# A change to a kernel

A Trainium2 kernel in raw Bass. Each change is traced through the code before it is run; then its result is given, and at the end why.

## The inputs

From the reference program:

~~~python
kernel_name = 'mk_seq_postln_d1_jaxref_r4_0bc02e'
~~~

The reference program's inputs, by name, type and shape:

~~~text
L0_attn_x: float32 [2, 2048, 256]
L0_attn_Wq: float32 [1024, 256]
L0_attn_Wk: float32 [1024, 256]
L0_attn_Wv: float32 [1024, 256]
L0_attn_Wo: float32 [256, 1024]
L0_attn_Wg: float32 [16, 256]
L0_attn_Wb: float32 [16, 256]
L0_attn_cq_w: float32 [1024, 1, 4]
L0_attn_cq_b: float32 [1024]
L0_attn_ck_w: float32 [1024, 1, 4]
L0_attn_ck_b: float32 [1024]
L0_attn_cv_w: float32 [1024, 1, 4]
L0_attn_cv_b: float32 [1024]
L0_ffn_gate_w: float32 [64, 256]
L0_ffn_gate_b: float32 [64]
L0_ffn_w1: float32 [64, 176, 256]
L0_ffn_w2: float32 [64, 256, 176]
L0_ffn_w3: float32 [64, 176, 256]
L0_ffn_ws1: float32 [352, 256]
L0_ffn_ws2: float32 [256, 352]
L0_ffn_ws3: float32 [352, 256]
~~~

## The kernel

This version passes the check below. Parts that the changes do not touch are left out, as marked.

~~~python
from contextlib import ExitStack
import concourse.bass as bass
from concourse import mybir
F32 = mybir.dt.float32
I32 = mybir.dt.int32
U32 = mybir.dt.uint32
ALU = mybir.AluOpType
ACT = mybir.ActivationFunctionType
AX = mybir.AxisListType
NB, T, D = 2, 2048, 256
H, HD = 16, 64
NPAIR = H // 2
NT = T // 128
NTOK = NB * T
NTILE = NB * NT
C = 64
TAPS = 4
E, K, CAP, I = 64, 6, 128, 176
SI = 2 * I
NSLOT = E * CAP
EPS = 1e-5
NEG = -1e30
BIG = 3e38
C_ID, C_INCL, C_SUF, C_MASK, C_STRICT, C_ONES, C_FLAG, C_TOK, C_EBASE, C_OFF, C_EYE, C_LATER, C_END = (
    0, 128, 256, 384, 448, 576, 704, 720, 721, 785, 849, 1105, 1122)
def view(t, offset, *dims, parts=None):
    row = t[:, :].ap[0][0] if len(t.shape) == 2 else t[tuple([slice(None)] * len(t.shape))].ap[0][0]
    first, count = parts or (0, t.shape[0])
    return bass.AP(t, first * row + offset, [[row, count], *[list(d) for d in dims]])
LATENCY = 0.3
ENGINES = ("pe", "dve", "act", "pool", "sp")
COST = {"pe": 0.107, "dve": 0.34, "act": 0.27, "pool": 0.65, "sp": 0.1, "gather": 1.04}
class Queue:
    BEFORE = 2
    def __init__(self, nc, ctx, tag, tiles, split):
        self.split = split
        self.nc, self.ctx, self.tag, self.U = nc, ctx, tag, tiles
        self.lists, self.names, self.sems, self.per = {}, {}, {}, {}
        self.gpsimd_dmas, self.found = set(), None
        self.waits = ctx.enter_context(nc.semaphore(f"{tag}_waits"))
    def sem(self, key):
        if key not in self.sems:
            self.sems[key] = self.ctx.enter_context(self.nc.semaphore(f"{self.tag}_{key}"))
            self.per[key] = 0
        return self.sems[key]
    def before(self, key):
        return 0 if key in self.gpsimd_dmas else self.BEFORE
    def op(self, stream, slot, tile, eng, name, fn, after=(), cost=None, dma=False):
        key = f"{name}{tile % self.U}" if dma else f"{stream}_{eng}"
        self.sem(key)
        if dma and eng == "pool":
            self.gpsimd_dmas.add(key)
        inc = 16 if dma else 1
        self.per[key] += inc
        self.lists.setdefault((stream, slot), []).append(
            (eng, fn, tile, tuple(after), key, inc, cost or COST["gather" if dma and eng == "pool" else eng], name))
        if name:
            self.names[(name, tile % self.U)] = (key, self.per[key], tile)
    def order(self, streams):
        if self.found:
            return self.found
        finished = {}
        free = dict.fromkeys(ENGINES, 0.0)
        for body in range(4):
            order = {eng: [] for eng in ENGINES}
            self.begins = max(free.values())
            lines = {(s, eng): [] for eng in ENGINES for s in streams}
            for slot in range(self.U):
                for s in streams:
                    for x in self.lists.get((s, slot), []):
                        lines[s, x[0]].append(x)
            while any(lines.values()):
                best = None
                for rank, s in enumerate(streams):
                    for eng in ENGINES:
                        if not lines[s, eng]:
                            continue
                        x = lines[s, eng][0]
                        tile = x[2] + body * self.U
                        start = free[eng]
                        for ref in x[3]:
                            name, _, back = ref.partition("-")
                            wanted = tile - int(back or 0)
                            at = self.names[name, wanted % self.U][2]
                            if wanted >= at:
                                start = max(start, finished.get((name, wanted), 1e9))
                        if best is None or (start, rank) < best[:2]:
                            best = (start, rank, s, eng, x)
# ... lines 89 to 94 left out
                if name:
                    finished[name, x[2] + body * self.U] = start + x[6] + (2.5 if x[5] == 16 else LATENCY)
        self.found, self.period = order, max(free.values()) - self.begins
        return order
    def emit(self, eng, handle, streams, c, keep=lambda tile: True):
        waited = {}
        for fn, tile, after, key, inc, *_ in self.order(streams)[eng]:
            if keep(tile):
                needs = {}
                for ref in after:
# ... lines 105 to 113 left out
                    if least > waited.get(sem_key, 0):
                        needs[sem_key] = waited[sem_key] = least
                values = [(sem_key, c.body * self.per[sem_key] + least) for sem_key, least in needs.items()]
                for sem_key, value in values:
                    handle.wait_ge(self.sems[sem_key], value)
# ... lines 119 to 124 left out
class Place:
    def __init__(self, pair, group, groups):
        self.pair, self.group = pair, group
        self.body = pair * groups + group
def gates_phase(nc, a, s):
    sem = s.sem
    with ExitStack() as own:
        gz = own.enter_context(nc.sbuf_tensor("gz", [128, NTILE, 32], F32))
        ga = own.enter_context(nc.sbuf_tensor("ga", [128, NTILE * 32], F32))
        ge = own.enter_context(nc.sbuf_tensor("ge", [128, NTILE * 32], F32))
        wgb = own.enter_context(nc.sbuf_tensor("wgb", [128, 2, 32], F32))
        xs = [own.enter_context(nc.sbuf_tensor(f"xs{i}", [128, 2, 512], F32)) for i in range(2)]
        rows = own.enter_context(nc.sbuf_tensor("rows", [128, 4, 128], F32))
        erows = own.enter_context(nc.sbuf_tensor("erows", [128, 4, 128], F32))
        pz = [own.enter_context(nc.psum_tensor(f"pz{i}", [128, 512], F32)) for i in range(2)]
        pg = own.enter_context(nc.psum_tensor("pg", [128, 512], F32))
        ps = own.enter_context(nc.psum_tensor("ps", [128, 512], F32))
        pr = own.enter_context(nc.psum_tensor("pr", [128, 512], F32))
# ... lines 143 to 148 left out
        def _(sp):
            sp.dma_start(s.const[:, :], a["const"]).then_inc(d_c, 16)
            sp.dma_start(wgb[:, :, :], a["wgb"]).then_inc(d_w, 16)
            with sp.Fori(0, 4) as q:
                for i in range(2):
                    sp.wait_ge(mm, q * 16 + 8 + 8 * i)
                    sp.dma_start(xs[i][:, :, :], a["xt"][:, :, bass.ds((q * 2 + i) * 512, 512)]).then_inc(d_x[i], 16)
            sp.dma_start(s.xt[:, :, :, :], a["xt"].rearrange("p c (b t) -> p c b t", b=NB)).then_inc(d_xt, 16)
            sp.wait_ge(dve, 8)
            sp.wait_ge(act, 4)
            for k in range(4):
                b, j = k // 2, k % 2 * 8
                sp.dma_start(bass.AP(s.gi_rows, j * NPAIR * 512 + b * 256, [[512, 8 * NPAIR], [128, 2], [1, 128]]),
                             rows[:, k, :]).then_inc(out, 16)
                sp.dma_start(bass.AP(s.eg_rows, j * NPAIR * 512 + b * 128, [[512, 8 * NPAIR], [256, 2], [1, 128]]),
                             erows[:, k, :]).then_inc(out, 16)
            sp.wait_ge(out, 128)
            sp.wait_ge(d_xt, 16)
        @block.tensor
        def _(pe):
            pe.wait_ge(d_c, 16)
            pe.wait_ge(d_w, 16)
            pe.sem_inc(mm, 16)
            with pe.Fori(0, 4) as q:
                for i in range(2):
                    pe.wait_ge(d_x[i], q * 16 + 16)
                    pe.wait_ge(ev, q * 2 + 1 + i)
                    for t in range(4):
                        for c in range(2):
                            pe.matmul(pz[i][:, t * 32:t * 32 + 32], xs[i][:, c, t * 128:t * 128 + 128], wgb[:, c, :],
                                      start=(c == 0), stop=(c == 1)).then_inc(mm, 1)
            g = view(gz, 0, (32, NTILE), (1, H))
            pe.wait_ge(dve, 3)
            pe.matmul(pg[:, :], s.const[:, C_INCL:C_INCL + 128], g, start=True, stop=True).then_inc(tr, 1)
            pe.matmul(ps[:, :], s.const[:, C_SUF:C_SUF + 128], g, start=True, stop=True).then_inc(tr, 1)
            pe.wait_ge(dve, 4)
            for k in range(4):
                pe.transpose(pr[:, k * 128:k * 128 + 128], ga[:, k * 128:k * 128 + 128],
                             s.const[:, C_ID:C_ID + 128]).then_inc(tr, 1)
        @block.vector
        def _(ve):
            ve.sem_inc(ev, 2)
            with ve.Fori(0, 4) as q:
                for i in range(2):
                    ve.wait_ge(mm, q * 16 + 24 + 8 * i)
                    ve.tensor_copy(gz[:, bass.ds((q * 2 + i) * 4, 4), :],
                                   pz[i][:, 0:128].rearrange("p (t g) -> p t g", t=4)).then_inc(ev, 1)
            z = view(gz, 0, (1, NTILE * 32))
            ve.wait_ge(ev, 10)
            ve.tensor_scalar(ga[:, :], z, -1.0, None, ALU.mult).then_inc(dve, 1)
            ve.wait_ge(dve, 1)
            ve.tensor_tensor(ga[:, :], ga[:, :], z, ALU.max).then_inc(dve, 1)
            ve.wait_ge(act, 2)
            ve.scalar_tensor_tensor(z, z, 0.0, ge[:, :], ALU.min, ALU.subtract).then_inc(dve, 1)
            ve.wait_ge(tr, 1)
            gi = ga[:, 0:NTILE * H]
            ve.tensor_copy(gi, pg[:, :]).then_inc(dve, 1)
            lb = view(gz, H, (32, NTILE), (1, H))
            ve.wait_ge(dve, 4)
            ve.tensor_tensor(s.cs[:, :, :], lb, view(ga, 0, (H, NTILE), (1, H)), ALU.subtract).then_inc(dve, 1)
            ve.wait_ge(tr, 2)
            ve.tensor_tensor(s.kd[:, :, :], lb, ps[:, :].rearrange("p (t h) -> p t h", h=H), ALU.add).then_inc(dve, 1)
            ve.wait_ge(tr, 6)
            ve.tensor_copy(view(rows, 0, (1, 512)), pr[:, :]).then_inc(dve, 1)
            ve.memset(s.minus_half[:, :], -0.5).then_inc(dve, 1)
        @block.scalar
        def _(ac):
            ac.wait_ge(dve, 2)
            ac.activation(ge[:, :], ga[:, :], ACT.Exp, scale=-1.0).then_inc(act, 1)
            ac.wait_ge(act, 1)
            ac.activation(ge[:, :], ge[:, :], ACT.Ln, bias=1.0).then_inc(act, 1)
            ac.wait_ge(dve, 6)
            ac.activation(s.kd[:, :, :], s.kd[:, :, :], ACT.Exp).then_inc(act, 1)
            ac.wait_ge(dve, 7)
            ac.activation(view(erows, 0, (1, 512)), view(rows, 0, (1, 512)), ACT.Exp).then_inc(act, 1)
class Memory:
    pass
def softless_rstd(op, name, dst, mv, eps, minus_half, after):
    op("pool", f"{name}_eps", lambda e, c: e.tensor_scalar(dst[:, :], mv[:, 1:2], EPS, None, ALU.add), after, .3)
    op("pool", name, lambda e, c: e.tensor_tensor(dst[:, :], dst[:, :], minus_half[:, :], ALU.pow), (f"{name}_eps",), .3)
def loops(nc, own, Q, streams, outer, inner, finish=None):
    block = own.enter_context(nc.Block())
    def program(eng):
        def _(handle):
            with handle.Fori(0, outer) as i:
                with handle.Fori(0, inner) as j:
                    Q.emit(eng, handle, streams, Place(i, j, inner))
            Q.emit(eng, handle, streams, Place(outer, 0, inner), keep=lambda tile: tile < 0)
            if finish:
                finish(eng, handle)
        return _
    for eng, on in (("pe", block.tensor), ("dve", block.vector), ("act", block.scalar),
                    ("pool", block.gpsimd), ("sp", block.sync)):
        on(program(eng))
def stores_done(Q, bodies, *names):
    def finish(eng, handle):
        if eng == "sp":
            for name in names:
                for k in range(Q.U):
                    key = f"{name}{k}"
                    late = Q.per[key] if Q.names[(name, k)][2] < 0 else 0
                    handle.wait_ge(Q.sems[key], (bodies + Q.before(key)) * Q.per[key] + late)
    return finish
def start_queue(nc, Q, fills, more=lambda ve, sem, done: done, loads=()):
    with ExitStack() as own:
        filled = own.enter_context(nc.semaphore(f"{Q.tag}_filled"))
        loaded = own.enter_context(nc.semaphore(f"{Q.tag}_loaded"))
        block = own.enter_context(nc.Block())
        @block.sync
        def _(sp):
            for dst, src in loads:
                sp.dma_start(dst, src).then_inc(loaded, 16)
            if loads:
                sp.wait_ge(loaded, 16 * len(loads))
        @block.vector
        def _(ve):
            for dst, value in fills:
                ve.memset(dst, value).then_inc(filled, 1)
            ve.wait_ge(filled, len(fills))
            ve.wait_ge(filled, more(ve, filled, len(fills)))
            for key, per in Q.per.items():
                if Q.before(key):
                    ve.sem_inc(Q.sems[key], Q.before(key) * per)
U = 8
LAG_K, LAG_B, LAG_C = 1, 6, 7
SUB = 16
BLOCK = SUB * C + SUB
MATRIX = C // SUB * BLOCK
PER_GROUP = 4 * 2 * MATRIX
def half(i):
    return (64 * i, 64)
def delta_phase(nc, a, s):
    with ExitStack() as own:
        def sb(name, cols):
            return own.enter_context(nc.sbuf_tensor(f"delta_{name}", [128, cols], F32))
        def many(name, cols):
            return [sb(f"{name}{i}", cols) for i in range(U)]
        BH = 4 * C
# ... lines 287 to 313 left out
        S = sb("S", NB * C)
        def bank(n, banks=1):
            return own.enter_context(nc.psum_tensor(f"delta_{n}", [128, 512 * banks], F32))
# ... lines 317 to 319 left out
        Q = Queue(nc, own, "dl", U, ("pe", "pool", "sp"))
        ident = s.const[:, C_ID:C_ID + 128]
        QKV = ((1, "k"), (2, "v"), (0, "q"))
        def projected(m):
            return p_b[:, 0:256] if m == 0 else p_a[:, 256 * (m - 1):256 * m]
        for k in range(U):
            def op(eng, name, fn, after=(), cost=None, k=k, **kw):
                Q.op("A", k, k, eng, name, fn, after, cost, **kw)
            last = (f"-{U}",)
            if k == 0:
# ... lines 330 to 366 left out
            for tap in (2, 1, 0):
                for m, n in QKV:
                    ym = view(y, m * 256, (128, NB), (1, 128))
                    to = view(kq[k % 2], 256, (128, NB), (1, 128)) if (n, tap) == ("q", 0) else ym
                    op("dve", f"conv_{n}{tap}", lambda e, c, m=m, tap=tap, ym=ym, to=to: e.scalar_tensor_tensor(
                        to, view(hist, m * 262 + tap, (131, NB), (1, 128)),
                        cw[:, m * 5 + tap:m * 5 + tap + 1], ym, ALU.mult, ALU.add),
                        (f"hist_{n}", f"conv_{n}{tap + 1}") + (("ga1-2", "kqg-2") if (n, tap) == ("q", 0) else ()), .4)
            for m, n in QKV[:2]:
# ... lines 376 to 381 left out
            op("pool", "mask", lambda e, c, k=k: e.tensor_tensor(
                view(rm[k % 2], 0, (C, 4), (1, C)), view(rm[k % 2], 0, (C, 4), (1, C)),
                view(s.const, C_MASK, (0, 4), (1, C)), ALU.add), ("R",))
            op("pool", "arg", lambda e, c, k=k: e.tensor_tensor(
                view(rm[k % 2], 0, (2 * C, NB), (C, 2), (1, C)), view(rm[k % 2], 0, (2 * C, NB), (C, 2), (1, C)),
                view(s.cs, (c.group * U + k) * H + c.pair * 2, (NT * H, NB), (1, 2), (0, C)), ALU.add), ("mask",))
            op("act", "exp", lambda e, c, k=k: e.activation(
                view(ex[k % 2], 1, (C + 1, 4), (1, C)), view(rm[k % 2], 0, (C, 4), (1, C)), ACT.Exp),
# ... lines 390 to 393 left out
        for slot in range(U):
            tile = slot - LAG_K
            k = tile % U
            def op(eng, name, fn, after=(), cost=None, slot=slot, tile=tile, **kw):
                Q.op("K", slot, tile, eng, name, fn, after, cost, **kw)
            op("pool", "sq", lambda e, c, k=k: e.tensor_tensor(sq[:, :], kv[k][:, 0:256], kv[k][:, 0:256], ALU.mult),
               ("kv", "ss-1"))
            op("dve", "ss", lambda e, c: e.tensor_reduce(
                norm2[:, :], sq[:, :].rearrange("p (g d) -> p g d", d=HD), AX.X, ALU.add), ("sq", "rnorm-1"))
            op("pool", "clip", lambda e, c: e.tensor_scalar(norm2[:, :], norm2[:, :], 1e-24, None, ALU.max), ("ss",), .2)
            op("pool", "rnorm", lambda e, c: e.tensor_tensor(
# ... lines 405 to 438 left out
        for slot, tile in ((1, -1), (5, 3)):
            def op(eng, name, fn, after=(), cost=None, slot=slot, tile=tile, **kw):
                Q.op("I", slot, tile, eng, name, fn, after, cost, **kw)
            part = tile % U // 4
            op("sp", "BR", lambda e, c, part=part: e.dma_start(
# ... lines 444 to 460 left out
        for slot in range(U):
            tile = slot - LAG_B
            k = tile % U
            x = xd[k % 2]
            def op(eng, name, fn, after=(), cost=None, slot=slot, tile=tile):
                Q.op("B", slot, tile, eng, name, fn, after, cost)
            t = tile
            last = t // 4 * 4 + 3 - t
# ... lines 469 to 473 left out
            def products(name, dst, lhs, rhs, after):
                for g in range(4):
                    for ch in range(2):
                        op("pe", name if g + ch == 4 else None, lambda e, c, g=g, ch=ch: e.matmul(
                            view(dst, g * C, (1, C), parts=half(ch)), view(lhs[0], lhs[1] + g * C, (1, C), parts=half(ch)),
                            view(rhs[0], rhs[1] + g * C, (1, C), parts=half(ch)), start=True, stop=True), after)
# ... lines 480 to 491 left out
        for slot in range(U):
            tile = slot - LAG_C
            k = tile % U
            def op(eng, name, fn, after=(), cost=None, slot=slot, tile=tile, **kw):
                Q.op("C", slot, tile, eng, name, fn, after, cost, **kw)
            if tile == 0:
                op("dve", "S_start", lambda e, c: e.tensor_scalar(
                    S[:, :], S[:, :], s.const[:, bass.ds(c.group * U + C_FLAG, 1)], None, ALU.mult), ("S1-1",))
            for ch in range(2):
# ... lines 501 to 533 left out
                for b in range(NB):
                    op("dve", f"S{ch}" if b else None, lambda e, c, b=b, ch=ch, k=k: e.scalar_tensor_tensor(
                        view(S, b * C, (1, C)), view(S, b * C, (1, C)),
                        view(eg[k], (b * 2 + ch) * (C + 1) + C, (1, 1)), view(p_ks, 512 + 128 + b * C, (1, C)),
                        ALU.mult, ALU.add), (f"ds{ch}", "EG"))
                for b in range(NB):
                    for h in range(2):
# ... lines 541 to 547 left out
            op("sp", "OUT", lambda e, c, slot=slot, k=k: e.dma_start(
                bass.AP(s.ot, (c.body * U + slot) * 128 * 256, [[256, 128], [1, 256]]), o[k % 2][:, :]),
                ("out",), dma=True)
        def more(ve, sem, done):
            for t in eg:
                ve.memset(view(t, 0, (C + 1, 4), (1, 1)), 1.0).then_inc(sem, 1)
            return done + U
# ... lines 555 to 557 left out
        start_queue(nc, Q, [(t[:, :], 0.0) for t in zeros], more, cleared)
        loops(nc, own, Q, ("C", "I", "A", "B", "K"), NPAIR, NT // U, stores_done(Q, NPAIR * NT // U, "OUT"))
def mix_phase(nc, a, s):
    U = 4
    with ExitStack() as own:
        def sb(name, cols, dt=F32):
            return own.enter_context(nc.sbuf_tensor(f"mix_{name}", [128, cols], dt))
        def two(name, cols, dt=F32):
            return [sb(f"{name}{i}", cols, dt) for i in range(2)]
# ... lines 567 to 576 left out
        slot, tok = two("slot", 8, I32), two("tok", 1, I32)
        tokf = sb("tokf", 1)
        gate, ht = sb("gate", SP3), sb("ht", SP3)
        mhalf = s.minus_half
        def bank(n):
            return own.enter_context(nc.psum_tensor(f"mix_{n}", [128, 512], F32))
        p_y = [bank("p_y0"), bank("p_y1")]
        p_tt, p_g, p_c, p_h1, p_h3, p_z = bank("p_tt"), bank("p_g"), bank("p_c"), bank("p_h1"), bank("p_h3"), bank("p_z")
        Q = Queue(nc, own, "mx", U, ("dve", "pool"))
        ident = s.const[:, C_ID:C_ID + 128]
        for slot_ in range(U):
            k = slot_ % 2
            def op(eng, name, fn, after=(), cost=None, slot_=slot_, **kw):
                Q.op("P", slot_, slot_, eng, name, fn, after, cost, **kw)
            row = lambda c, t=slot_: c.pair * T + (c.group * U + t) * 128
            op("sp", "OT", lambda e, c, k=k, t=slot_: e.dma_start(
# ... lines 593 to 597 left out
            for p in range(NPAIR):
                op("pe", "yproj" if p == NPAIR - 1 else None, lambda e, c, p=p, k=k: e.matmul(
                    p_y[k][:, 0:D], ot[k][:, p * 128:p * 128 + 128], wo[:, p * D:p * D + D],
                    start=(p == 0), stop=(p == NPAIR - 1)), ("OT", "res-2"), .44)
            op("dve", "res", lambda e, c, k=k: e.tensor_tensor(y1[k][:, :], p_y[k][:, 0:D], xr[k][:, :], ALU.add),
               ("yproj", "XR", "x1-2"))
            op("dve", "st", lambda e, c, k=k: e.bn_stats(st[:, :], y1[k][:, :]), ("res",))
            op("dve", "mv", lambda e, c, k=k: e.bn_aggr(mv[k][:, :], st[:, :]), ("st", "x1-2"), .15)
        for slot_ in range(U):
            tile = slot_ - 1
            k = tile % 2
            def op(eng, name, fn, after=(), cost=None, slot_=slot_, tile=tile, **kw):
                Q.op("N", slot_, tile, eng, name, fn, after, cost, **kw)
            softless_rstd(op, "rstd", rstd, mv[k], EPS, mhalf, ("mv", "x1-1"))
            op("dve", "x1", lambda e, c, k=k: e.tensor_scalar(
                x1[k][:, :], y1[k][:, :], mv[k][:, 0:1], rstd[:, 0:1], ALU.subtract, ALU.mult),
                ("rstd", "X1-2", "x1tr-2", "xz-2"))
            op("sp", "X1", lambda e, c, k=k, d=tile: e.dma_start(
                bass.AP(s.x1, (c.body * U + (d + 1)) * 128 * D, [[D, 128], [1, D]]), x1[k][:, :]), ("x1",), dma=True)
            for ch in range(2):
                op("pe", "x1tr" if ch else None, lambda e, c, ch=ch, k=k: e.transpose(
# ... lines 619 to 621 left out
        for slot_ in range(U):
            tile = slot_ - 2
            k = tile % 2
            def op(eng, name, fn, after=(), cost=None, stream="R", slot_=slot_, tile=tile, **kw):
                narrow = stream == "R" and eng == "dve"
                Q.op(stream, slot_, tile, eng, name, fn, after, 0.15 if narrow else cost, **kw)
            for ch in range(2):
                op("pe", "logits" if ch else None, lambda e, c, ch=ch, k=k: e.matmul(
                    p_g[:, 0:E], x1t[k][:, ch * 128:ch * 128 + 128], gw[:, ch * E:ch * E + E],
                    start=(ch == 0), stop=(ch == 1)), ("x1t", "escore-1"))
            op("dve", "negmax", lambda e, c: e.tensor_reduce(negmax[:, :], p_g[:, 0:E], AX.X, ALU.max, negate=True),
               ("logits", "escore-1"))
            op("act", "escore", lambda e, c, k=k: e.activation(
                score[k][:, :], p_g[:, 0:E], ACT.Exp, bias=negmax[:, 0:1], accum_out=expsum[:, 0:1]), ("negmax", "wk-2", "rsum-1"))
            op("dve", "rsum", lambda e, c: e.reciprocal(rsum[:, :], expsum[:, :]), ("escore",))
            op("dve", "score", lambda e, c, k=k: e.tensor_scalar(
                score[k][:, :], score[k][:, :], rsum[:, 0:1], None, ALU.mult), ("rsum",))
            op("dve", "biased", lambda e, c, k=k: e.tensor_tensor(biased[:, 0:E], score[k][:, :], gb[:, :], ALU.add), ("score",))
            op("dve", "m8", lambda e, c: e.max(m8[:, :], biased[:, 0:E]), ("biased",))
            op("dve", "m6", lambda e, c: e.tensor_copy(m6[:, 0:K], m8[:, 0:K]), ("m8",))
            op("dve", "rep", lambda e, c: e.match_replace(rep[:, :], m6[:, :], biased[:, :], -BIG), ("m6",))
            op("dve", "mask", lambda e, c, k=k: e.tensor_tensor(mask[k][:, :], rep[:, 0:E], biased[:, 0:E], ALU.not_equal),
               ("rep", "counts-2", "keep-2"))
            def sop(*args, **kw):
                op(*args, stream="F", **kw)
            for name, wt, dst in (("up1", ws1, p_h1), ("up3", ws3, p_h3)):
                for piece in range(3):
                    for ch in range(2):
                        sop("pe", name if piece * 2 + ch == 5 else None,
                           lambda e, c, wt=wt, dst=dst, piece=piece, ch=ch, k=k: e.matmul(
                               dst[:, piece * 128:piece * 128 + 128],
                               wt[:, ch * SP3 + piece * 128:ch * SP3 + piece * 128 + 128],
                               x1t[k][:, ch * 128:ch * 128 + 128], start=(ch == 0), stop=(ch == 1)),
                           ("x1t", "h-1"))
            sop("act", "tanh", lambda e, c: e.activation(gate[:, :], p_h1[:, 0:SP3], ACT.Tanh, scale=0.5), ("up1", "h-1"))
            sop("dve", "silu", lambda e, c: e.scalar_tensor_tensor(
                gate[:, :], gate[:, :], 1.0, p_h1[:, 0:SP3], ALU.add, ALU.mult), ("tanh",))
            sop("dve", "h", lambda e, c: e.scalar_tensor_tensor(
                ht[:, :], gate[:, :], 0.5, p_h3[:, 0:SP3], ALU.mult, ALU.mult), ("silu", "up3", "down-1"))
            for piece in range(3):
                sop("pe", "down" if piece == 2 else None, lambda e, c, piece=piece: e.matmul(
                    p_z[:, 0:D], ht[:, piece * 128:piece * 128 + 128], ws2[:, piece * D:piece * D + D],
                    start=(piece == 0), stop=(piece == 2)), ("h", "xz-1"), .44)
            sop("dve", "xz", lambda e, c, k=k, d=tile: e.tensor_tensor(
                view(s.xz, (c.body * U + (d + 4)) * D, (1, D)), p_z[:, 0:D], x1[k][:, :], ALU.add), ("down", "x1"))
        for slot_ in range(U):
            tile = slot_ - 3
            k = tile % 2
            def op(eng, name, fn, after=(), cost=None, slot_=slot_, tile=tile, **kw):
                Q.op("S", slot_, tile, eng, name, fn, after, 0.17 if eng == "dve" else cost, **kw)
            op("pe", None, lambda e, c, k=k: e.matmul(p_c[:, 64:128], s.const[:, C_STRICT:C_STRICT + 128], mask[k][:, :],
                                                 start=True, stop=True), ("mask", "cnt-1"))
            op("pe", "counts", lambda e, c, k=k: e.matmul(p_c[:, 128:192], s.const[:, C_ONES:C_ONES + 128], mask[k][:, :],
                                                     start=True, stop=True), ("mask", "cnt-1"))
            if tile == 0:
                op("dve", "cnt_start", lambda e, c: e.tensor_scalar(
                    cnt[:, :], cnt[:, :], s.const[:, bass.ds(c.body + C_FLAG, 1)], None, ALU.mult), ("cnt-1",))
            op("dve", "pos", lambda e, c: e.tensor_tensor(pos[:, :], p_c[:, 64:128], cnt[:, :], ALU.add),
               ("counts", "cnt_start" if tile == 0 else "cnt-1"))
            op("dve", "cnt", lambda e, c: e.tensor_tensor(cnt[:, :], p_c[:, 128:192], cnt[:, :], ALU.add), ("pos",))
            op("dve", "keep", lambda e, c, k=k: e.scalar_tensor_tensor(
                keep[:, :], pos[:, :], float(CAP), mask[k][:, :], ALU.is_lt, ALU.mult), ("cnt",))
            op("dve", "back", lambda e, c: e.tensor_tensor(pos[:, :], s.ebase[:, :], pos[:, :], ALU.subtract), ("keep",))
            op("dve", "val", lambda e, c: e.tensor_tensor(val[:, :], pos[:, :], keep[:, :], ALU.mult), ("back",))
            op("dve", "wk", lambda e, c, k=k: e.tensor_tensor(wk[:, :], score[k][:, :], keep[:, :], ALU.mult), ("val",))
            op("dve", "v8", lambda e, c: e.max(v8[:, :], val[:, :]), ("wk",))
            op("dve", "slot", lambda e, c, k=k: e.tensor_scalar(
                slot[k][:, :], v8[:, :], -1.0, float(NSLOT), ALU.mult, ALU.add), ("v8", "scattered-2"))
            op("dve", "slot_g", lambda e, c, k=k, d=tile: e.tensor_scalar(
                view(s.gslot, (c.body * U + (d + 4)) * 8, (1, 8)), slot[k][:, :], float(NSLOT - 1), float(CAP), ALU.min, ALU.add), ("slot",))
            for i in range(K):
                op("dve", f"w{i}", lambda e, c, i=i: e.scalar_tensor_tensor(
                    junk[:, :], val[:, :], v8[:, i:i + 1], wk[:, :], ALU.is_equal, ALU.mult,
                    accum_out=w6[:, i:i + 1]), ("slot_g",) + ((f"w{i - 1}",) if i else ()))
            op("dve", "w6", lambda e, c, d=tile: e.tensor_copy(
                view(s.gweight, (c.body * U + (d + 4)) * 8, (1, K)), w6[:, 0:K]), (f"w{K - 1}",))
            op("dve", "tok", lambda e, c, k=k: e.tensor_copy(tok[k][:, :], tokf[:, :]), ("scattered-2",))
            op("dve", "tokf", lambda e, c: e.tensor_scalar(tokf[:, :], tokf[:, :], 128.0, None, ALU.add), ("tok",))
            for i in range(K):
                op("pool", "SC", lambda e, c, i=i, k=k: e.indirect_dma_start(
                    out=s.tok.ap(), out_offset=bass.IndirectOffsetOnAxis(ap=slot[k][:, i:i + 1], axis=0),
                    in_=tok[k][:, :], in_offset=None, bounds_check=NSLOT - 1, oob_is_err=False),
                    ("slot", "tok"), dma=True)
            op("sp", "scattered", None, ("SC",))
        def more(ve, sem, done):
            ve.tensor_scalar(tokf[:, :], s.const[:, C_TOK:C_TOK + 1], -384.0, None, ALU.add).then_inc(sem, 1)
            return done + 1
        start_queue(nc, Q, [(t[:, :], 0.0) for t in (*x1t, *x1, *y1, *mv, *score, *mask, wk, val)] + [(cnt[:, :], 1e6), (m6[:, :], -BIG / 2), (biased[:, :], -BIG / 2)],
                    more, [(wo[:, :], a["wo"]), (gw[:, :], a["gw"]), (ws1[:, :], a["ws1"]), (ws3[:, :], a["ws3"]),
                           (ws2[:, :], a["ws2"]),
                           (gb[:, :], bass.AP(a["gb"].tensor, 0, [[0, 128], [1, E]])),
                           (s.tok.ap().rearrange("(p n) o -> p (n o)", p=128), a["zeros"])])
        bodies = NTILE // U
        loops(nc, own, Q, ("N", "S", "R", "F", "P"), NB, NT // U, stores_done(Q, bodies, "X1", "SC"))
def expert_phase(nc, a, s):
    U = 4
    with ExitStack() as own:
        def sb(name, cols, dt=F32):
            return own.enter_context(nc.sbuf_tensor(f"expert_{name}", [128, cols], dt))
        def several(name, cols, dt=F32):
            return [sb(f"{name}{i}", cols, dt) for i in range(U)]
        REST = I - 128
        tokens, by_expert, as_float = sb("tokens", E, I32), sb("by_expert", CAP, I32), sb("as_float", CAP)
        idx, xb, xbt = several("idx", 1, I32), several("xb", D), several("xbt", D)
        w13, w2a, w2b = several("w13", 2 * SI), several("w2a", D), several("w2b", D)
        gate, he, het, yb = several("eg", I), several("he", I), several("het", 256), several("yb", D)
        def bank(n):
            return own.enter_context(nc.psum_tensor(f"expert_{n}", [128, 512], F32))
        p_xt, p_h, p_ht, p_yb = bank("p_xt"), [bank("p_eh0"), bank("p_eh1")], bank("p_ht"), bank("p_yb")
        Q = Queue(nc, own, "ex", U, ("pool",))
        ident = s.const[:, C_ID:C_ID + 128]
        for k in range(U):
            def op(eng, name, fn, after=(), cost=None, k=k, **kw):
                Q.op("X", k, k, eng, name, fn, after, cost, **kw)
            op("sp", "W13", lambda e, c, k=k: e.dma_start(
                w13[k][:, :], a["w13"][bass.ds(c.body * U + k, 1), :, :].rearrange("a p n -> (a p) n")),
               (f"eh-{U}",), dma=True)
            op("sp", "W2", lambda e, c, k=k: e.dma_start(
                w2a[k][:, :], a["w2"][bass.ds(c.body * U + k, 1), 0:128, :].rearrange("a p n -> (a p) n")),
               (f"edown-{U}",), dma=True)
            op("sp", "W2", lambda e, c, k=k: e.dma_start(
                w2b[k][0:REST, :], a["w2"][bass.ds(c.body * U + k, 1), 128:I, :].rearrange("a p n -> (a p) n")),
               (f"edown-{U}",), dma=True)
            op("dve", "idx", lambda e, c, k=k: e.tensor_copy(idx[k][:, :], tokens[:, bass.ds(c.body * U + k, 1)]), (f"xbtr-{U}",))
            op("pool", "XB", lambda e, c, k=k: e.indirect_dma_start(
                out=xb[k][:, :], out_offset=None, in_=s.x1.ap(),
                in_offset=bass.IndirectOffsetOnAxis(ap=idx[k][:, 0:1], axis=0)), ("idx", f"xbtr-{U}"), dma=True)
            for ch in range(2):
                op("pe", "xbtr" if ch else None, lambda e, c, ch=ch, k=k: e.transpose(
                    p_xt[:, ch * 128:ch * 128 + 128], xb[k][:, ch * 128:ch * 128 + 128], ident), ("XB", "xbt-1"))
            op("act", "xbt", lambda e, c, k=k: e.activation(xbt[k][:, :], p_xt[:, 0:D], ACT.Copy), ("xbtr", f"eh-{U}"))
            for ch in range(2):
                op("pe", "eh" if ch else None, lambda e, c, ch=ch, k=k: e.matmul(
                    p_h[k % 2][:, 0:SI], xbt[k][:, ch * 128:ch * 128 + 128], w13[k][:, ch * SI:ch * SI + SI],
                    start=(ch == 0), stop=(ch == 1)), ("xbt", "W13", "ehid-2"), .62)
        for slot in range(U):
            tile = slot - 1
            k = tile % U
            def op(eng, name, fn, after=(), cost=None, slot=slot, tile=tile, **kw):
                Q.op("Y", slot, tile, eng, name, fn, after, cost, **kw)
            op("act", "etanh", lambda e, c, k=k: e.activation(gate[k][:, :], p_h[k % 2][:, 0:I], ACT.Tanh, scale=0.5),
               ("eh", f"ehid-{U}"))
            op("dve", "esilu", lambda e, c, k=k: e.scalar_tensor_tensor(
                gate[k][:, :], gate[k][:, :], 1.0, p_h[k % 2][:, 0:I], ALU.add, ALU.mult), ("etanh",))
            op("dve", "ehid", lambda e, c, k=k: e.scalar_tensor_tensor(
                he[k][:, :], gate[k][:, :], 0.5, p_h[k % 2][:, I:SI], ALU.mult, ALU.mult), ("esilu", f"htr-{U}"))
            op("pe", None, lambda e, c, k=k: e.transpose(p_ht[:, 0:128], he[k][:, 0:128], ident), ("ehid", "het-1"))
            op("pe", "htr", lambda e, c, k=k: e.transpose(p_ht[0:REST, 128:256], he[k][:, 128:I], ident), ("ehid",))
            op("act", None, lambda e, c, k=k: e.activation(het[k][:, 0:128], p_ht[:, 0:128], ACT.Copy), ("htr", f"edown-{U}"))
            op("act", "het", lambda e, c, k=k: e.activation(
                het[k][0:REST, 128:256], p_ht[0:REST, 128:256], ACT.Copy), ("htr",))
            op("pe", None, lambda e, c, k=k: e.matmul(
                p_yb[:, 0:D], het[k][:, 0:128], w2a[k][:, :], start=True, stop=False), ("het", "W2", "yb-1"), .44)
            op("pe", "edown", lambda e, c, k=k: e.matmul(
                p_yb[:, 0:D], het[k][0:REST, 128:256], w2b[k][0:REST, :], start=False, stop=True), (), .44)
            op("dve", "yb", lambda e, c, k=k: e.tensor_copy(yb[k][:, :], p_yb[:, 0:D]), ("edown", f"YB-{U}"))
            op("sp", "YB", lambda e, c, k=k, slot=slot: e.dma_start(
                bass.AP(s.yb, (c.body * U + slot) * CAP * D, [[D, 128], [1, D]]), yb[k][:, :]), ("yb",), dma=True)
        start_queue(nc, Q, [(t[:, :], 0.0) for t in (*gate, *he, *het, *w2a, *w2b, *p_h)],
                    loads=[(by_expert[0:E, :], bass.AP(s.tok, 0, [[CAP, E], [1, CAP]]))])
        turned = own.enter_context(nc.semaphore("ex_turned"))
        with nc.Block() as block:
            @block.vector
            def _(ve):
                ve.tensor_copy(as_float[0:E, :], by_expert[0:E, :]).then_inc(turned, 1)
                ve.wait_ge(turned, 2)
                ve.tensor_scalar(tokens[:, :], p_ht[:, 0:E], 128.0, None, ALU.add).then_inc(turned, 1)
            @block.tensor
            def _(pe):
                pe.wait_ge(turned, 1)
                pe.transpose(p_ht[:, 0:E], as_float[0:E, :], s.const[0:E, C_ID:C_ID + E]).then_inc(turned, 1)
        loops(nc, own, Q, ("Y", "X"), 1, E // U, stores_done(Q, E // U, "YB"))
def combine_phase(nc, a, s, out):
    U = 4
    with ExitStack() as own:
        def sb(name, cols, dt=F32):
            return own.enter_context(nc.sbuf_tensor(f"combine_{name}", [128, cols], dt))
        def several(name, cols, dt=F32):
            return [sb(f"{name}{i}", cols, dt) for i in range(U)]
        idx, wt, g, acc, res = several("cidx", 8, I32), several("cw8", 8), several("g", K * D), several("acc", D), several("res", D)
        st, mv, rstd = sb("cst", 6), sb("cmv", 2), sb("crstd", 1)
        Q = Queue(nc, own, "co", U, ("dve", "pool"))
        for k in range(U):
            def op(eng, name, fn, after=(), cost=None, k=k, **kw):
                Q.op("G", k, k, eng, name, fn, after, cost, **kw)
            op("dve", "idx", lambda e, c, k=k: e.tensor_copy(
                idx[k][:, :], view(s.gslot, (c.body * U + (k + 4)) * 8, (1, 8))), (f"acc{K - 1}-{U}",))
            op("dve", "wt", lambda e, c, k=k: e.tensor_copy(
                wt[k][:, 0:K], view(s.gweight, (c.body * U + (k + 4)) * 8, (1, K))), (f"acc{K - 1}-{U}",))
            for i in range(K):
                op("pool", "G", lambda e, c, i=i, k=k: e.indirect_dma_start(
                    out=g[k][:, i * D:i * D + D], out_offset=None, in_=s.yb.ap(),
                    in_offset=bass.IndirectOffsetOnAxis(ap=idx[k][:, i:i + 1], axis=0)), ("idx", f"acc{K - 1}-{U}"), dma=True)
            op("sp", "gathered", None, ("G",))
        for slot in range(U):
            tile = slot - 1
            k = tile % U
            def op(eng, name, fn, after=(), cost=None, slot=slot, tile=tile, **kw):
                Q.op("S", slot, tile, eng, name, fn, after, cost, **kw)
            for i in range(K):
                op("dve", f"acc{i}", lambda e, c, i=i, k=k, d=tile: e.scalar_tensor_tensor(
                    acc[k][:, :], g[k][:, i * D:i * D + D], wt[k][:, i:i + 1],
                    acc[k][:, :] if i else view(s.xz, (c.body * U + (d + 4)) * D, (1, D)), ALU.mult, ALU.add),
                    ("gathered", f"acc{i - 1}" if i else "wt"))
            op("dve", "st", lambda e, c, k=k: e.bn_stats(st[:, :], acc[k][:, :]), (f"acc{K - 1}",))
            op("dve", "mv", lambda e, c: e.bn_aggr(mv[:, :], st[:, :]), ("st", "rstd-1"))
            softless_rstd(op, "rstd", rstd, mv, EPS, s.minus_half, ("mv", "res-1"))
            op("dve", "res", lambda e, c, k=k: e.tensor_scalar(
                res[k][:, :], acc[k][:, :], mv[:, 0:1], rstd[:, 0:1], ALU.subtract, ALU.mult), ("rstd", f"RES-{U}"))
            op("sp", "RES", lambda e, c, k=k, d=tile: e.dma_start(
                bass.AP(out, (c.body * U + (d + 1)) * 128 * D, [[D, 128], [1, D]]), res[k][:, :]), ("res",), dma=True)
        start_queue(nc, Q, [(t[:, :], 0.0) for t in (*g, *wt)])
        loops(nc, own, Q, ("S", "G"), 1, NTILE // U, stores_done(Q, NTILE // U, "RES"))
def program(nc, a, out):
    with ExitStack() as ctx:
        s = Memory()
        def sb(name, shape, dt=F32):
            return ctx.enter_context(nc.sbuf_tensor(name, shape, dt))
        s.sem = lambda name: ctx.enter_context(nc.semaphore(name))
        s.const = sb("const", [128, C_END])
        s.minus_half = sb("minus_half", [128, 1])
        s.ebase = s.const[:, C_EBASE:C_EBASE + E]
        s.gi_rows = nc.dram_tensor("gi_rows", [NTILE * H, 128], F32, kind="Internal")
        s.eg_rows = nc.dram_tensor("eg_rows", [NTILE * H, 128], F32, kind="Internal")
        s.ot = nc.dram_tensor("ot", [NPAIR * NT + U, 128, NB * 128], F32, kind="Internal")
        s.n_scratch = [nc.dram_tensor(f"n_scratch{i}", [PER_GROUP * 8], F32, kind="Internal") for i in range(2)]
        s.x_scratch = [nc.dram_tensor(f"x_scratch{i}", [PER_GROUP * 8], F32, kind="Internal") for i in range(2)]
        s.x1 = nc.dram_tensor("x1", [128 + NTOK, D], F32, kind="Internal")
        s.tok = nc.dram_tensor("slot_tokens", [NSLOT, 1], I32, kind="Internal")
        s.yb = nc.dram_tensor("slot_rows", [NSLOT + CAP, D], F32, kind="Internal")
        with ExitStack() as attention:
            s.xt = attention.enter_context(nc.sbuf_tensor("xt", [128, 2, NB, T], F32))
            s.cs = attention.enter_context(nc.sbuf_tensor("cs", [128, NTILE, H], F32))
            s.kd = attention.enter_context(nc.sbuf_tensor("kd", [128, NTILE, H], F32))
            gates_phase(nc, a, s)
            delta_phase(nc, a, s)
        s.gslot = sb("gslot", [128, (NTILE + 4) * 8], I32)
        s.gweight = sb("gweight", [128, (NTILE + 4) * 8])
        s.xz = sb("xz", [128, (NTILE + 4) * D])
        mix_phase(nc, a, s)
        expert_phase(nc, a, s)
        combine_phase(nc, a, s, out)
def constants():
    import numpy as np
    c = np.zeros((128, C_END), np.float32)
    i, j = np.indices((128, 128))
    same = i // C == j // C
    c[:, C_ID:C_ID + 128] = i == j
    c[:, C_INCL:C_INCL + 128] = same & (i <= j)
    c[:, C_SUF:C_SUF + 128] = same & (i > j)
    c[:, C_MASK:C_MASK + C] = np.where(i[:, :C] % C <= j[:, :C], 0, NEG)
    c[:, C_STRICT:C_STRICT + 128] = i < j
    c[:, C_ONES:C_ONES + 128] = 1
    c[:, C_FLAG:C_FLAG + 16] = np.arange(16) > 0
    c[:, C_TOK] = np.arange(128)
    c[:, C_OFF:C_OFF + C] = i[:, :C] % C // SUB != j[:, :C] // SUB
    c[:, C_EYE:C_EYE + SUB * SUB] = np.eye(SUB).reshape(-1)
    c[:, C_LATER:C_LATER + 17] = np.arange(17) != 1
    c[:, C_EBASE:C_EBASE + E] = NSLOT - CAP * np.arange(E)
    return c
def kernel(**inputs):
    import numpy as np
    import concourse.bacc as bacc
    from concourse.bass_utils import run_bass_kernel_spmd
    g = {k.removeprefix("L0_"): np.asarray(v) for k, v in inputs.items()}
    f = np.ascontiguousarray
    def in_chunks(m):
        return f(m.T.reshape(2, 128, -1).transpose(1, 0, 2).reshape(128, -1))
    def padded(m, rows):
        return np.concatenate([m, np.zeros((rows - m.shape[0], m.shape[1]), m.dtype)])
    x = g["attn_x"].reshape(NTOK, D)
    qkv = np.stack([g[f"attn_W{n}"].reshape(NPAIR, 128, 2, 128) for n in "qkv"])
    conv = np.stack([np.concatenate([g[f"attn_c{n}_w"][:, 0, :], g[f"attn_c{n}_b"][:, None]], 1)
                     .reshape(NPAIR, 128, TAPS + 1) for n in "qkv"])
    arrays = {
        "const": constants(),
        "x": f(x),
        "xt": f(x.T.reshape(2, 128, NTOK).transpose(1, 0, 2)),
        "wgb": f(np.concatenate([g["attn_Wg"], g["attn_Wb"]]).T.reshape(2, 128, 32).transpose(1, 0, 2)),
        "wqkv": f(qkv.transpose(1, 4, 3, 0, 2).reshape(NPAIR, 128, 2 * 3 * 128)),
        "cw": f(conv.transpose(1, 2, 0, 3).reshape(NPAIR, 128, 3 * (TAPS + 1))),
        "wo": f(g["attn_Wo"].T.reshape(NPAIR, 128, D).transpose(1, 0, 2).reshape(128, NPAIR * D)),
        "gw": in_chunks(g["ffn_gate_w"]),
        "gb": f(g["ffn_gate_b"].reshape(1, E)),
        "ws1": in_chunks(padded(g["ffn_ws1"], 384)),
        "ws3": in_chunks(padded(g["ffn_ws3"], 384)),
        "ws2": f(padded(g["ffn_ws2"].T, 384).reshape(3, 128, D).transpose(1, 0, 2).reshape(128, 3 * D)),
        "w13": f(np.concatenate([g["ffn_w1"], g["ffn_w3"]], 1).transpose(0, 2, 1).reshape(E, 2, 128, SI)
                 .transpose(0, 2, 1, 3).reshape(E, 128, 2 * SI)),
        "w2": f(g["ffn_w2"].transpose(0, 2, 1)),
        "zero_rows": np.zeros((128, PER_GROUP * 8 // 128), np.float32),
        "zeros": np.zeros((128, NSLOT // 128), np.int32),
    }
    nc = bacc.Bacc("TRN2", target_bir_lowering=False, num_devices=1)
    a = {n: nc.dram_tensor(f"in_{n}", v.shape, mybir.dt.from_np(v.dtype), kind="ExternalInput").ap()
         for n, v in arrays.items()}
    out = nc.dram_tensor("out", (128 + NTOK, D), F32, kind="ExternalOutput")
# ... lines 919 to 922 left out
~~~

## The check

Each version is built for the chip and then run in the instruction-level simulator with its race detector on. The run must end, and the outputs must be finite and agree with the reference within bounds. A version can fail by a data race, a semaphore race, a deadlock, NaN or inf, wrong values, a read of memory that it has not written, or a refusal by the build. The simulator fills memory that was never written with NaN and refuses most reads of bytes that still belong to an earlier tile.

## Change 1, to the kernel above

~~~diff
--- before.py
+++ after.py
@@ -18,6 +18,7 @@
 E, K, CAP, I = 64, 6, 128, 176
 SI = 2 * I
 NSLOT = E * CAP
+SLOT_ROW = 2 * CAP
 EPS = 1e-5
 NEG = -1e30
 BIG = 3e38
@@ -688,7 +689,7 @@
             op("dve", "slot", lambda e, c, k=k: e.tensor_scalar(
                 slot[k][:, :], v8[:, :], -1.0, float(NSLOT), ALU.mult, ALU.add), ("v8", "scattered-2"))
             op("dve", "slot_g", lambda e, c, k=k, d=tile: e.tensor_scalar(
-                view(s.gslot, (c.body * U + (d + 4)) * 8, (1, 8)), slot[k][:, :], float(NSLOT - 1), float(CAP), ALU.min, ALU.add), ("slot",))
+                view(s.gslot, (c.body * U + (d + 4)) * 8, (1, 8)), slot[k][:, :], float(NSLOT - 1), float(SLOT_ROW), ALU.min, ALU.add), ("slot",))
             for i in range(K):
                 op("dve", f"w{i}", lambda e, c, i=i: e.scalar_tensor_tensor(
                     junk[:, :], val[:, :], v8[:, i:i + 1], wk[:, :], ALU.is_equal, ALU.mult,
@@ -750,15 +751,15 @@
                 op("pe", "xbtr" if ch else None, lambda e, c, ch=ch, k=k: e.transpose(
                     p_xt[:, ch * 128:ch * 128 + 128], xb[k][:, ch * 128:ch * 128 + 128], ident), ("XB", "xbt-1"))
             op("act", "xbt", lambda e, c, k=k: e.activation(xbt[k][:, :], p_xt[:, 0:D], ACT.Copy), ("xbtr", f"eh-{U}"))
-            for ch in range(2):
-                op("pe", "eh" if ch else None, lambda e, c, ch=ch, k=k: e.matmul(
-                    p_h[k % 2][:, 0:SI], xbt[k][:, ch * 128:ch * 128 + 128], w13[k][:, ch * SI:ch * SI + SI],
-                    start=(ch == 0), stop=(ch == 1)), ("xbt", "W13", "ehid-2"), .62)
         for slot in range(U):
             tile = slot - 1
             k = tile % U
             def op(eng, name, fn, after=(), cost=None, slot=slot, tile=tile, **kw):
                 Q.op("Y", slot, tile, eng, name, fn, after, cost, **kw)
+            for ch in range(2):
+                Q.op("H", slot, tile, "pe", "eh" if ch else None, lambda e, c, ch=ch, k=k: e.matmul(
+                    p_h[k % 2][:, 0:SI], xbt[k][:, ch * 128:ch * 128 + 128], w13[k][:, ch * SI:ch * SI + SI],
+                    start=(ch == 0), stop=(ch == 1)), ("xbt", "W13", "ehid-2"), .62)
             op("act", "etanh", lambda e, c, k=k: e.activation(gate[k][:, :], p_h[k % 2][:, 0:I], ACT.Tanh, scale=0.5),
                ("eh", f"ehid-{U}"))
             op("dve", "esilu", lambda e, c, k=k: e.scalar_tensor_tensor(
@@ -770,6 +771,11 @@
             op("act", None, lambda e, c, k=k: e.activation(het[k][:, 0:128], p_ht[:, 0:128], ACT.Copy), ("htr", f"edown-{U}"))
             op("act", "het", lambda e, c, k=k: e.activation(
                 het[k][0:REST, 128:256], p_ht[0:REST, 128:256], ACT.Copy), ("htr",))
+        for slot in range(U):
+            tile = slot - 2
+            k = tile % U
+            def op(eng, name, fn, after=(), cost=None, slot=slot, tile=tile, **kw):
+                Q.op("Z", slot, tile, eng, name, fn, after, cost, **kw)
             op("pe", None, lambda e, c, k=k: e.matmul(
                 p_yb[:, 0:D], het[k][:, 0:128], w2a[k][:, :], start=True, stop=False), ("het", "W2", "yb-1"), .44)
             op("pe", "edown", lambda e, c, k=k: e.matmul(
@@ -777,7 +783,7 @@
             op("dve", "yb", lambda e, c, k=k: e.tensor_copy(yb[k][:, :], p_yb[:, 0:D]), ("edown", f"YB-{U}"))
             op("sp", "YB", lambda e, c, k=k, slot=slot: e.dma_start(
                 bass.AP(s.yb, (c.body * U + slot) * CAP * D, [[D, 128], [1, D]]), yb[k][:, :]), ("yb",), dma=True)
-        start_queue(nc, Q, [(t[:, :], 0.0) for t in (*gate, *he, *het, *w2a, *w2b, *p_h)],
+        start_queue(nc, Q, [(t[:, :], 0.0) for t in (*gate, *he, *het, *xbt, *w13, *w2a, *w2b, *p_h)],
                     loads=[(by_expert[0:E, :], bass.AP(s.tok, 0, [[CAP, E], [1, CAP]]))])
         turned = own.enter_context(nc.semaphore("ex_turned"))
         with nc.Block() as block:
@@ -790,7 +796,7 @@
             def _(pe):
                 pe.wait_ge(turned, 1)
                 pe.transpose(p_ht[:, 0:E], as_float[0:E, :], s.const[0:E, C_ID:C_ID + E]).then_inc(turned, 1)
-        loops(nc, own, Q, ("Y", "X"), 1, E // U, stores_done(Q, E // U, "YB"))
+        loops(nc, own, Q, ("H", "Z", "Y", "X"), 1, E // U, stores_done(Q, E // U, "YB"))
 def combine_phase(nc, a, s, out):
     U = 4
     with ExitStack() as own:
@@ -848,7 +854,7 @@
         s.x_scratch = [nc.dram_tensor(f"x_scratch{i}", [PER_GROUP * 8], F32, kind="Internal") for i in range(2)]
         s.x1 = nc.dram_tensor("x1", [128 + NTOK, D], F32, kind="Internal")
         s.tok = nc.dram_tensor("slot_tokens", [NSLOT, 1], I32, kind="Internal")
-        s.yb = nc.dram_tensor("slot_rows", [NSLOT + CAP, D], F32, kind="Internal")
+        s.yb = nc.dram_tensor("slot_rows", [SLOT_ROW + NSLOT, D], F32, kind="Internal")
         with ExitStack() as attention:
             s.xt = attention.enter_context(nc.sbuf_tensor("xt", [128, 2, NB, T], F32))
             s.cs = attention.enter_context(nc.sbuf_tensor("cs", [128, NTILE, H], F32))
~~~

### Trace

1. The hunks in order.
- Hunk 1 adds `SLOT_ROW = 2 * CAP` = 256.
- Hunk 2: `slot_g` adds 256 instead of 128 to the row index in `s.gslot`.
- Hunk 3: the `eh` matmuls into `p_h[k % 2]` move from stream X (tile = slot) to stream H (tile = slot − 1), with semaphore `H_pe`.
- Hunk 4: the `p_yb` matmuls, `yb` and `YB` move from stream Y to stream Z (tile = slot − 2), with semaphores `Z_pe` and `Z_dve`. `k` for `YB0..3` shifts.
- Hunk 5: `xbt` and `w13` are zero-filled.
- Hunk 6: the stream order becomes ("H", "Z", "Y", "X").
- Hunk 7: `s.yb` grows from 8320 to 8448 rows.

The wait arithmetic in `emit` and part of `order` are left out; references are read as the printed lines of `order` resolve them, `wanted = tile - int(back or 0)`.

2. Do writer and reader of `s.yb` agree? `YB` writes block `c.body * U + slot`, and expert e = 4·body + slot − 2.
- Body 0: slots 0 and 1 write blocks 0 and 1 (tiles −2, −1). Slot 2 writes expert 0 at row 256.
- Body 8, slot 1: block 33, expert 31.
- Body 15, slot 3: block 63, expert 61.
- Tail (`Place(1, 0, 16)`, body 16, tile < 0): blocks 64 and 65, experts 62 and 63.

The last row is 66·128 − 1 = 8447, inside 8448. `slot` = 8192 − (8192 − 128e − pos) = 128e + pos, plus 256, which is block e + 2. A dropped choice gives min(8192, 8191) + 256 = 8447, a written row. The indices match.

3. Are first reads covered? H at tile −1 in body 0 reads `xbt[3]` and `w13[3]`, both newly zeroed, and writes `p_h[1]`. Z at tiles −2 and −1 reads `het[2]`, `het[3]`, `w2a[2..3]` and `w2b[2..3]`, all in the fill list. `start=True` overwrites `p_yb` before `yb` reads it. The added memsets are VectorE writes of fp32 SBUF, counted by `len(fills)`. Nothing unwritten is read.

4. Does every write-after-read still have a real predecessor in body 0? `order` counts a reference only when `wanted >= at`, so a reference to a tile before the first registered one waits for nothing.
- `eh` and `ehid` are registered at tiles −1, 0, 1, 2. `edown`, `yb` and `YB` are at −2, −1, 0, 1.
- `W13` tile 3 needs `eh-4` = tile −1, with at = −1. This is real, so the load of `w13[3]` follows H's read of the zeros. `xbt` tile 3 has the same `eh-4`.
- `W2` tile 2 needs `edown-4` = −2, with at = −2, real. Tile 3 needs −1, real. Tiles 0 and 1 need −4 and −3, and nothing read those buffers earlier.
- The copy into `het[2]` at tile 2 needs `edown` −2, real. The copy into `het[3]` at tile 3 needs `edown` −1.

All of these close on the quoted references.

5. Some references are empty in body 0. Y at tile −1 writes `het[3]` (its `edown-4` = −5 is empty), and Z at tile −1 reads it. That read carries `"het"` at tile −1, with at = −1, so it waits. Z at tile −2 asks for `het` −2, registered at 2, which is empty, and it reads the zero fill. `W2` at −2 and −1 is likewise empty, and step 4 shows the loads wait for those reads. The unnamed copy `het[k][:, 0:128]` precedes the named one on ScalarE, whose queue the Trainium skill's "PSUM — Partial Sum Buffer" calls strict FIFO, and each op adds to the same key `Y_act`.

6. PSUM banks, one tensor per bank.
- `p_h[t % 2]`: `eh`(t) waits on `ehid-2`, the last VectorE reader of that bank. That reader follows `esilu`, which follows `etanh`. `etanh`(t) waits on `eh`(t). For t = −1, 0 the wanted tiles −3 and −2 are empty and only the fill touched the banks. t = 1 waits on `ehid`(−1), the same bank 1.
- The unnamed `ch = 0` matmul has the same `after`. The named `ch = 1` matmul completes after it, since "TensorE: Matmul & The Clock Gate" states that matmuls start and end in program order.
- `p_yb`: the first matmul waits on `yb-1`, and `yb` waits on `edown`. At tile −1, `yb`(−2) is real. `edown` has no references but sits behind its partner in the line (Z, pe). `start=True` clears bits only in its own bank, so an H, X or Y matmul between the two does no harm.
- `p_ht`: the transposes and copies stay in Y with `het-1`.

No bank is shared by two engines without a reference.

7. Can the per-engine orders form a cycle? Within a body each line is popped only from its head, so in-body references must be acyclic.
- `xbt`(0) → `eh`(0) → `ehid`(0) → `htr` → `het`(0) → `edown`(0).
- `W13`(3) and `xbt`(3) need `eh`(−1), which needs only the previous body.
- `W2`(2) needs `edown`(−2), whose inputs `het`(−2), `W2`(−2) and `yb`(−3) come from the previous body.
- `W2`(3) needs `edown`(−1), which needs `het`(−1), then `eh`(−1).
- `yb`(t) needs `YB-4`, one body back.

On SP, `YB`(−2) needs `yb`(−2), and `W2`(2) needs `edown`(−2). Neither depends on a later SP instruction. The greedy choice takes the smallest start, and an unfinished producer costs 1e9, so a ready head is always chosen first and the result is one topological order. Backward references reach at most one body, inside `BEFORE = 2`. No cycle appears.

8. Semaphores and the tail. `H_pe`, `Z_pe` and `Z_dve` are created by `op` before `start_queue` pre-increments the keys in `Q.per` for which `Q.before(key)` is not 0. In the loops each has one incrementing engine. The `YB` keys keep one DMA per body each, and `yb`(t) waiting on `YB`(t − 4) keeps one transfer per semaphore in flight.

The tail runs H(−1), Y(−1), Z(−2), Z(−1). Their needs `xbt`(63), `W13`(63), `W2`(62, 63) and `het`(62) come from body 15, and `het`(63) from the tail itself.

`stores_done` gives `late` = 16 for `YB2` and `YB3` (tiles −2, −1): (16 + 2)·16 + 16 = 304, against 32 + 17·16 = 304 increments. `YB0` and `YB1` wait for 288 = 32 + 16·16. The counts agree.

9. Weighing. No step reached a fault. The riskiest new access is the `W13`/`xbt` write to slot 3 in body 0 against H's tile −1 read, closed by `f"eh-{U}"`. Next is the shifted block index, closed by `float(SLOT_ROW)` and the 8448 rows. The remaining doubt lies in the wait arithmetic of `emit`. The version is expected to pass.

Verdict before the run: it passes the check (chance of passing: 88 in 100).

### Result

The version passed the check.

## Why change 1 passed

A near version read memory that it had not written, or went out of bounds:

~~~text
RuntimeError: Attempt to read data for sbuf tensor expert_xbt3 (id: 169) accessed memory that's potentially conflicting with
  - mix_gw (line 565, 
~~~

From that version to this one:

~~~diff
--- before.py
+++ after.py
@@ -784,5 +784,5 @@
             op("sp", "YB", lambda e, c, k=k, slot=slot: e.dma_start(
                 bass.AP(s.yb, (c.body * U + slot) * CAP * D, [[D, 128], [1, D]]), yb[k][:, :]), ("yb",), dma=True)
-        start_queue(nc, Q, [(t[:, :], 0.0) for t in (*gate, *he, *het, *w2a, *w2b, *p_h)],
+        start_queue(nc, Q, [(t[:, :], 0.0) for t in (*gate, *he, *het, *xbt, *w13, *w2a, *w2b, *p_h)],
                     loads=[(by_expert[0:E, :], bass.AP(s.tok, 0, [[CAP, E], [1, CAP]]))])
         turned = own.enter_context(nc.semaphore("ex_turned"))
~~~

The moved `eh` matmuls now run in stream H at `tile = slot - 1`. In body 0, slot 0 has tile −1 and `k = tile % U` = 3, so TensorE reads `xbt[3]` and `w13[3]` before tile 3's `xbt` copy or `W13` load has run. Before the change, `eh` ran at tile = slot, after `("xbt", "W13")` of the same tile, so those buffers needed no fill. The line that keeps it right is the longer fill list in `start_queue`: `(*gate, *he, *het, *xbt, *w13, *w2a, *w2b, *p_h)`. The near version lacks `*xbt, *w13` and stopped on a read of `expert_xbt3` conflicting with `mix_gw`: the bytes still belonged to the mix phase's tile. The message does not name the reader, but the `eh` matmul is the only instruction in `expert_phase` that reads `xbt`, and in body 0 only tile −1 has `k` = 3. The rule is the simulator's, as the check states it: most reads of bytes that still belong to an earlier tile are refused. Tile −1's result goes to block 1 of `s.yb` (rows 128 to 255), below the lowest gathered row, 256, so on a chip the stale read would likely not reach the output (not run). The other risk, the extra lag, is closed by `float(SLOT_ROW)`: expert e lands in block e + 2, last row 8447 of 8448.

The trace in hindsight. Step 3 decided it: H at tile −1 reads `xbt[3]` and `w13[3]`, both newly zeroed; the near version's message names `expert_xbt3`. Step 2's block arithmetic (last row 8447 of 8448) and step 8's counts (304 and 288) recount correctly. Steps 4, 5, 7 and 8 rested on the left-out wait arithmetic of `emit` and the left-out part of `order`, read from the printed reference test. The pass settles that doubt for the simulator, not for the chip. Step 9 ranked the `eh-4` ordering first, while the near run points to the fill line.

To carry over. When a stage of a software pipeline moves to a later lag, list the buffers its negative tiles read in the first body before any load or instruction has written them, and check that each is in the fill list. Then check that the store offset, the gather offset and the scratch size all shift by the same lag.
